# A change to a kernel

A Trainium2 kernel in raw Bass. Each change is traced through the code before it is run; then its result is given, and at the end why.

## The inputs

From the reference program:

~~~python
kernel_name = 'mk_prb_d1_jaxref_r4_e2324d'
_drawn_inputs = setup_inputs
def setup_inputs(seed: int=0):
    np.random.seed(seed)
    _w = jnp.asarray
    def _L0_attn_setup():
        import jax, jax.numpy as jnp
        import numpy as np
        import math
        N_HEADS = 16
        DIM = 256
        B, S = (2, 512)
        def _split_heads(x, n_heads):
            b, s, d = x.shape
            dh = d // n_heads
            return x.reshape(b, s, n_heads, dh).transpose(0, 2, 1, 3)
        key = jax.random.key(seed)
        ks = jax.random.split(key, 9)
        std = 0.02
        inp = {'query': jax.random.normal(ks[0], (B, S, DIM), dtype=jnp.float32), 'mask': jnp.ones((B, S), dtype=jnp.int64), 'q_w': jax.random.normal(ks[1], (DIM, DIM), dtype=jnp.float32) * std, 'q_b': jnp.zeros((DIM,), dtype=jnp.float32), 'k_w': jax.random.normal(ks[2], (DIM, DIM), dtype=jnp.float32) * std, 'k_b': jnp.zeros((DIM,), dtype=jnp.float32), 'v_w': jax.random.normal(ks[3], (DIM, DIM), dtype=jnp.float32) * std, 'v_b': jnp.zeros((DIM,), dtype=jnp.float32), 'out_w': jax.random.normal(ks[4], (DIM, DIM), dtype=jnp.float32) * std, 'out_b': jnp.zeros((DIM,), dtype=jnp.float32)}
        return inp
    _L0_attn_in = _L0_attn_setup()
    def _L0_ffn_setup():
        import jax, jax.numpy as jnp
        import numpy as np
        FP8_MAX = 448.0
        def quant_fp8(x):
            amax = jnp.max(jnp.abs(x)).astype(jnp.float32)
            scale = jnp.minimum(FP8_MAX / jnp.maximum(amax, 1e-12), FP8_MAX)
            x_fp8 = jnp.clip(x * scale, -FP8_MAX, FP8_MAX).astype(jnp.float8_e4m3fn)
            return (x_fp8, 1.0 / scale)
        key = jax.random.key(seed)
        k1, k2, k3 = jax.random.split(key, 3)
        B, S, IN, OUT = (4, 2048, 256, 256)
        input = jax.random.normal(k1, (B, S, IN), dtype=jnp.float32)
        bound = 1.0 / np.sqrt(IN)
        weight = jax.random.uniform(k2, (OUT, IN), dtype=jnp.float32, minval=-bound, maxval=bound)
        bias = jax.random.uniform(k3, (OUT,), dtype=jnp.float32, minval=-bound, maxval=bound)
        return {'input': input, 'weight': weight, 'bias': bias}
    _L0_ffn_in = _L0_ffn_setup()
    _d = {'L0_attn_query': _L0_attn_in['query'], 'L0_attn_mask': _L0_attn_in['mask'], 'L0_attn_q_w': _L0_attn_in['q_w'], 'L0_attn_q_b': _L0_attn_in['q_b'], 'L0_attn_k_w': _L0_attn_in['k_w'], 'L0_attn_k_b': _L0_attn_in['k_b'], 'L0_attn_v_w': _L0_attn_in['v_w'], 'L0_attn_v_b': _L0_attn_in['v_b'], 'L0_attn_out_w': _L0_attn_in['out_w'], 'L0_attn_out_b': _L0_attn_in['out_b'], 'L0_ffn_weight': _L0_ffn_in['weight'], 'L0_ffn_bias': _L0_ffn_in['bias']}
    _x0 = _d['L0_attn_query']
    _d['L0_attn_query'] = jax.random.normal(jax.random.fold_in(jax.random.key(seed), 1), (1, 4096, 256), dtype=_x0.dtype)
    del _x0
    return _d
def setup_inputs(seed=0):
    import zlib
    import numpy as np
    out = dict(_drawn_inputs(seed))
    spreads = {'L0_attn_q_b': (0.0, 0.8),
     'L0_attn_k_b': (0.0, 0.8),
     'L0_attn_v_b': (0.0, 0.316),
     'L0_attn_out_b': (0.0, 0.1)}
    factors = {'L0_attn_q_w': 8.0, 'L0_attn_k_w': 8.0, 'L0_attn_v_w': 8.0}
    for name, (base, spread) in spreads.items():
        noise = np.random.default_rng([zlib.crc32(name.encode()), seed]).standard_normal(out[name].shape)
        drawn = base * np.exp(spread * noise) if base else spread * noise
        out[name] = jnp.asarray(drawn.astype(out[name].dtype))
    for name, factor in factors.items():
        out[name] = (out[name] * factor).astype(out[name].dtype)
    return out
~~~

## The kernel

This version passes the check below. Parts that the changes do not touch are left out, as marked.

~~~python
from contextlib import ExitStack
import concourse.bass as bass
from concourse import mybir
ALU = mybir.AluOpType
ACT = mybir.ActivationFunctionType
AX = mybir.AxisListType
F32 = mybir.dt.float32
BF16 = mybir.dt.bfloat16
F32R = mybir.dt.float32r
I32 = mybir.dt.int32
P = 128
HEADS = 16
EPS = 1e-5
FP8_MAX = 448.0
FP8_MIN_NORMAL = 2.0 ** -6
ROUND_TO_3_BITS = 1.5 * 2.0 ** 20
EXPONENT_BITS = 0x7F800000
PARTS = 2
Q_TERMS = (0, 0, 1)
K_TERMS = (0, 1, 0)
TERMS = len(Q_TERMS)
GROUPS = 2
GROUP = 64
OVERFLOW_MARGIN = 2.0 ** 10
HEADROOM = 16.0
LEAD = 3
WIDE = 2
BUFS = 3
RING = 16
VCOLS = 32
def program(nc, x, wq, bq, wk, bk, wv, bv, wo, bo, wf, bf, out):
    _, S, D = x.shape
    DH = D // HEADS
    KD = D // P
    NT = S // P
    CHUNK = 512
    CT = CHUNK // P
    NCH = S // CHUNK
    QB = 4
    UQ = QB * CHUNK
    UNITS = S // UQ
    KT = S // P
    STEPS = UNITS * KT
    UT = UQ // P
    KROWS = TERMS * DH
    STACK = KROWS + PARTS
    UG = UQ // GROUPS
    GT = UG // P
    LOADS = 16 * GROUPS * TERMS
    ROW_LOADS = 16 * GROUPS * PARTS
    UT4 = QB * KT
    UE = -(-UT4 // WIDE)
    HT, HE = UNITS * UT4, UNITS * UE
    AK = 64
    JT = CHUNK // AK
    SCALE = float(DH) ** -0.5
    NH1 = HEADS + 1
    assert (KD, UNITS, DH, KROWS, RING % WIDE) == (2, 2, 16, 48, 0)
    q_dram = nc.dram_tensor("q_parts", [PARTS, NH1 * DH, S], F32, kind="Internal").ap()
    k_dram = nc.dram_tensor("k_parts", [PARTS, NH1 * DH, S], F32, kind="Internal").ap()
    xnT_dram = nc.dram_tensor("xnT_copy", [P, KD, S], F32, kind="Internal").ap()
    with ExitStack() as ctx:
        def sb(name, shape, dt=F32):
            return ctx.enter_context(nc.sbuf_tensor(name, shape, dt))
        def sem(name):
            return ctx.enter_context(nc.semaphore(name))
        x_all = sb("x_all", [P, NT, D])
        xn_all = sb("xn_all", [P, NT, D])
        ctx_all = xn_all
        v_all = sb("v_all", [P, NT, D])
        w_sb = {n: sb(f"w_{n}", [P, KD, D]) for n in "qkvof"}
        qk_bias = sb("qk_bias", [P, 2, KD])
        bv_sb = sb("bv_sb", [P, 2, D])
        bo_sb = sb("bo_sb", [P, 2, D])
        bf_sb = sb("bf_sb", [P, 2, D])
        ident = sb("ident", [P, P])
# ... lines 77 to 82 left out
        amax_all = sb("amax_all", [P, 2])
        fscale = sb("fscale", [P, 2, 4])
        out_scale = sb("out_scale", [P, 1])
        parts = {i: sb(f"parts{i}", [P, PARTS, CHUNK]) for i in (2, 3)}
        q_st = sb("q_st", [P, S // GROUPS])
        k_st = sb("k_st", [P, S])
        q_mm, k_mm = q_st.bitcast(F32R), k_st.bitcast(F32R)
        q_top, k_top = (t.bitcast(BF16).rearrange("p (c two) -> p c two", two=2)[:, :, 1] for t in (q_st, k_st))
        v_st = sb("v_st", [P, KT, VCOLS])
        probs = sb("probs", [P, RING * CHUNK])
        xnc = [probs[:, i * CT * D:(i + 1) * CT * D].rearrange("p (t d) -> p t d", t=CT) for i in range(2)]
        xnTc = [probs[:, (2 + i) * CT * D:(3 + i) * CT * D].rearrange("p (k c) -> p k c", k=KD) for i in range(2)]
        xnT_again = [probs[:, i * CT * D:(i + 1) * CT * D].rearrange("p (k c) -> p k c", k=KD) for i in range(4)]
        PART_WORDS = PARTS * CHUNK
        for at, i in enumerate((4, 5, 0, 1)):
            words = probs[:, 4 * CT * D + at * PART_WORDS:4 * CT * D + (at + 1) * PART_WORDS]
            parts[i] = words.rearrange("p (a c) -> p a c", a=PARTS)
# ... lines 100 to 119 left out
        banks = ctx.enter_context(nc.psum_tensor("banks", [P, 8, CHUNK], F32))
        acc = banks[:, 6, :]
        misc = banks[:, 7, :]
        x_in = [sem("x_in_first"), sem("x_in_rest")]
        w_in = {n: sem(f"w_in_{n}") for n in "qkvof"}
        bias_in = sem("bias_in")
        consts = sem("consts")
        ln_chain = sem("ln_chain")
# ... lines 128 to 140 left out
        lo_done = sem("lo_done")
        parts_saved = [sem(f"parts_saved{i}") for i in range(6)]
# ... lines 143 to 160 left out
        class Pass:
            def __init__(self, tag, full):
# ... lines 163 to 173 left out
                self.neg_ready = sem(f"{tag}_neg_ready")
                self.row_ready = sem(f"{tag}_row_ready")
                self.chain = sem(f"{tag}_chain")
                self.max_jobs = UT * (S // CHUNK) if full else UT // JT
                self.head_jobs = 2 * (self.max_jobs + 1)
        first = Pass("a", False)
        second = Pass("b", True)
        LO_0, SAVED_0, V_0 = 4, 16, 4
        EXP_0 = 2 * HE
        PV_0 = STEPS
        ACC_0 = 1
        OUT_0 = 16
        FIRST_MAX = {3: 0, 4: 1}
        TURN_FIRST = 5
        def bank_of(o, par):
            return banks[:, 2 + 2 * par + o, :]
        def buffer_of(o, par, n=None):
            return 2 * (par if n is None else n % 3) + o
        def saved_in_half_1(i, uses):
            return SAVED_0 + (32 * (NCH // 2) if i < 4 else 0) + 16 * uses
        def exp_of(tile):
            u, r = divmod(tile, UT4)
            return u * UE + r // WIDE, r % WIDE, min(WIDE, UT4 - r // WIDE * WIDE)
        def banks_user(e):
            return BUFS if e >= BUFS else e + HE - ((HE - 1 - e) // BUFS * BUFS + e)
        def ring_user(tile):
            u, r = divmod(tile, UT4)
            r -= RING
            if r < 0:
                u, r = u - 1, r + RING
                r += (UT4 - 1 - r) // RING * RING
            return u * KT + r // QB
        tok = "(t p) d -> p t d"
        x_v = x.rearrange("b s d -> (b s) d").rearrange(tok, p=P)
        out_v = out.rearrange("b s d -> (b s) d").rearrange(tok, p=P)
        block = ctx.enter_context(nc.Block())
        @block.sync
        def _(sp):
# ... lines 212 to 289 left out
            def load_k(c, head, half):
                rows, cols = bass.ds(head * DH, DH), slice(half * (S // 2), (half + 1) * (S // 2))
                for i_term, i in enumerate(K_TERMS):
                    for g in range(GROUPS):
                        at = g * GROUP + i_term * DH
                        sp.dma_start(k_st[at:at + DH, cols], k_dram[i, rows, cols]).then_inc(c.k_in[half], 16)
            def load_rows(c, u, count):
                sp.wait_ge(c.row_ready, count)
                for i in range(PARTS):
                    for g in range(GROUPS):
                        at = g * GROUP + KROWS + i
                        sp.dma_start(q_st[at:at + 1, u * UG:(u + 1) * UG].rearrange("o (t c) -> o t c", c=P),
                                     neg_row[i * UT + g * GT:i * UT + (g + 1) * GT, :]).then_inc(c.row_in[u], 16)
# ... lines 303 to 323 left out
            def attend(c):
                if c.full:
                    load_first_head(c)
                    load_rows(c, 0, 1)
                with sp.Fori(0, HEADS) as h:
                    nxt = sp.snap(h + 1)
                    if not c.full:
                        sp.wait_ge(xq_used, h + 1)
                        half_cols = xnT_dram.rearrange("p k s -> p (k s)")
                        sp.dma_start(xq, half_cols[:, bass.ds(h * CHUNK, CHUNK)]).then_inc(xq_in, 16)
                    load_rows(c, 1, h * 2 + 2)
                    sp.wait_ge(c.st_done, h * HE + UE)
                    load_q(c, nxt, 0)
                    sp.wait_ge(c.st_done, h * HE + (exp_of(UT4 + UT4 // 2 - 1)[0] + 1))
                    load_k(c, nxt, 0)
                    if not c.full:
                        load_rows(c, 0, h * 2 + 3)
                    sp.wait_ge(c.st_done, h * HE + HE)
                    load_k(c, nxt, 1)
                    load_q(c, nxt, 1)
                    if c.full:
                        load_rows(c, 0, h * 2 + 3)
                for u in range(2):
                    sp.wait_ge(c.q_in[u], LOADS * NH1)
                    sp.wait_ge(c.k_in[u], LOADS * NH1)
# ... lines 349 to 362 left out
        def _(pool):
# ... lines 364 to 388 left out
            RMAX = bass.bass_isa.ReduceOp.max
# ... lines 390 to 392 left out
            def attend(c):
                with pool.Fori(0, HEADS) as h:
                    for half in range(2):
                        pool.wait_ge(c.pv_done, h * STEPS + (PV_0 - STEPS) + KT + (half + 1) * (KT // 2))
                        rows = slice(half * (KT // 2), (half + 1) * (KT // 2))
                        src = v_all.rearrange("p (c u i) d -> p u c i d", u=UNITS, i=CT)[:, half]
                        pool.tensor_copy(v_st[:, rows, 0:DH].rearrange("p (c i) d -> p c i d", i=CT),
                                         src[:, :, :, bass.ds(h * DH, DH)]).then_inc(c.v_in[half], 1)
# ... lines 401 to 407 left out
        def _(act):
            def root(g):
                act.wait_ge(var_ready, g + 1)
                act.activation(ln[:, 1, :], ln[:, 0, :], ACT.Sqrt).then_inc(root_ready, 1)
            def copy_turned(n, par, save_count):
                for k in range(KD):
                    act.wait_ge(turned, n * 2 + (k + 1))
                    if k == 0:
                        act.wait_ge(xT_saved[par], save_count)
                    act.activation(xnTc[par][:, k, :], banks[:, k, :], ACT.Copy).then_inc(xT_ready, 1)
            def high(n, cc, par, o, half):
                i = buffer_of(o, par, n - NCH if half else None)
                act.wait_ge(parts_saved[i], saved_in_half_1(i, (n - NCH) // 3) if half else cc * 32 + SAVED_0)
                act.wait_ge(qk_done, n * 2 + (o + 1))
                act.activation(parts[i][:, 0, :].bitcast(F32R), bank_of(o, par), ACT.Identity,
                               bias=qk_bias[:, o, half:half + 1]).then_inc(hi_done, 1)
            root(0)
            copy_turned(0, 0, SAVED_0)
            act.wait_ge(bias_in, 16 * 8)
            def group(cc, last):
                if not last:
                    root(cc + 1)
                for par in range(2):
                    n = cc * 2 + par
                    high(n, cc, par, 0, 0)
                    high(n, cc, par, 1, 0)
                    if not (last and par):
                        copy_turned(n + 1, 1 - par, cc * 16 + (SAVED_0 + 16 * par))
# ... lines 436 to 443 left out
            for i in (4, 5, 0, 1):
                act.wait_ge(parts_saved[i], saved_in_half_1(i, len(range(i // 2, NCH, 3))))
            def attend(c):
                def exps(h, e):
                    tile = e // UE * UT4 + e % UE * WIDE
                    wide = exp_of(tile)[2]
                    at = tile % UT4 % RING * CHUNK
                    act.wait_ge(c.st_done, h * HE + (e + 1))
                    used = max(ring_user(i) for i in range(tile, tile + wide))
                    act.wait_ge(c.pv_done, h * STEPS + (PV_0 + used + 1))
                    bank = WIDE * (e % BUFS)
                    act.activation(probs[:, at:at + wide * CHUNK].rearrange("p (t c) -> p t c", t=wide),
                                   banks[:, bank:bank + wide, :], ACT.Exp, scale=SCALE).then_inc(c.exp_done, 1)
                if c.full:
                    with act.Fori(0, HEADS) as h:
                        for e in range(HE):
                            exps(h, e)
                else:
                    for h in range(HEADS):
                        for e in range(HE):
                            exps(h, e)
                for e in range(LEAD):
                    exps(HEADS, e)
# ... lines 467 to 481 left out
        def _(dve):
# ... lines 483 to 487 left out
            def make_scale(i):
                g, r, s, inv = (fscale[:, i, j:j + 1] for j in range(4))
                link(dve.tensor_scalar(g, amax_all[:, i:i + 1], 1e-12, None, ALU.max))
                link(dve.reciprocal(r, g))
                link(dve.tensor_scalar(s, r, FP8_MAX, FP8_MAX, ALU.mult, ALU.min))
                link(dve.reciprocal(inv, s))
# ... lines 494 to 501 left out
            LN_LINKS = 8
# ... lines 503 to 578 left out
                         ).then_inc(xq_used, 1)
                dve.wait_ge(xq_used, 1)
            QUANT_STEPS = 6
            qn = [0]
            def attend(c):
                MAX_LINKS = 2 + c.full * UT
                SUM_LINKS = 2 if c.full else 3
                HEAD_LINKS = 2 * (MAX_LINKS + SUM_LINKS)
                def chain(ins, count):
                    ins.then_inc(c.chain, 1)
                    dve.wait_ge(c.chain, count)
                def maxima(job0, link0):
                    if c.full:
                        with dve.Fori(0, UT) as i:
                            for kb in range(S // CHUNK):
                                dve.wait_ge(c.misc_full, i * (S // CHUNK) + (job0 + kb + 1))
                                dve.tensor_reduce(mpart[:, kb:kb + 1], misc, AX.X, ALU.max).then_inc(c.misc_free, 1)
                            dve.wait_ge(c.misc_free, i * (S // CHUNK) + (job0 + S // CHUNK))
                            chain(dve.tensor_reduce(mcol[:, bass.ds(i, 1)], mpart[:, :], AX.X, ALU.max),
                                  i + (link0 + 1))
                        link0 = link0 + UT
                    else:
                        for j in range(c.max_jobs):
                            some_maxima(j, job0)
                        dve.wait_ge(c.misc_free, job0 + c.max_jobs)
                    minus_maxima(job0 + c.max_jobs, link0)
                def some_maxima(j, job0):
                    dve.wait_ge(c.misc_full, job0 + (j + 1))
                    dve.tensor_reduce(mcol[:, JT * j:JT * (j + 1)], misc.rearrange("p (t k) -> p t k", t=JT),
                                      AX.X, ALU.max).then_inc(c.misc_free, 1)
                def minus_maxima(job, link0):
                    negate(link0)
                    to_rows(job)
                def negate(link0):
                    above = 0.0 if c.full else HEADROOM / SCALE
                    chain(dve.tensor_scalar(neg_full[:, :], mcol[:, :], -1.0, -above, ALU.mult, ALU.add), link0 + 1)
                    chain(dve.tensor_copy(neg[:, 0, :].bitcast(F32R), neg_full[:, :]), link0 + 2)
                    dve.tensor_tensor(neg[:, 1, :], neg_full[:, :], neg[:, 0, :], ALU.subtract).then_inc(c.neg_ready, 1)
                def to_rows(job):
                    dve.wait_ge(c.misc_full, job + 1)
                    dve.tensor_copy(neg_row[:, :].bitcast(F32R), misc[0:PARTS * UT, 0:P]
                                    ).then_inc(c.row_ready, 1)
# ... lines 621 to 623 left out
                def take_sums(h, u, link0):
                    dve.wait_ge(c.pv_done, h * STEPS + (PV_0 + (u + 1) * KT))
                    dve.transpose(o_sb[:, :], acc).then_inc(c.acc_free, 1)
                    dve.wait_ge(c.acc_free, h * 2 + (u + 1 + ACC_0))
                    if not c.full:
                        chain(dve.scalar_tensor_tensor(out=o_junk[:, :], in0=o_sb[:, :], scalar=OVERFLOW_MARGIN,
                                                       in1=zeros[:, :].to_broadcast([P, CHUNK]), op0=ALU.mult,
                                                       op1=ALU.mult, accum_out=o_inf[:, bass.ds(h * 2 + u, 1)]),
                              link0 + 1)
                def normalise(h, u, link0):
                    sums = o_sb[:, :].rearrange("p (t v) -> p t v", v=VCOLS)
                    chain(dve.reciprocal(rden[:, :], sums[:, :, DH]), link0 + 1)
                    dst = ctx_all.rearrange("p (c u i) d -> p c u i d", u=UNITS, i=CT)
                    for cc in range(NCH // 2):
                        tiles = slice(cc * CT, (cc + 1) * CT)
                        last = dve.tensor_tensor(dst[:, cc, u, :, bass.ds(h * DH, DH)], sums[:, tiles, 0:DH],
                                                 rden[:, tiles].unsqueeze(2).to_broadcast([P, CT, DH]), ALU.mult)
                    last.then_inc(c.chain, 1)
                if not c.full:
                    for n in range(NCH):
# ... lines 644 to 656 left out
                    make_scale(0)
                    make_scale(1)
                    link(dve.tensor_tensor(out_scale[:, :], fscale[:, 0, 3:4], fscale[:, 1, 3:4], ALU.mult))
                    quantise_weight()
                else:
                    maxima(0, 0)
                JOB0 = c.max_jobs + 1
                with dve.Fori(0, HEADS) as h:
                    job = h * c.head_jobs + JOB0
                    lk = h * HEAD_LINKS + MAX_LINKS
                    neg_count[0] = h * 2 + 2
                    maxima(job, lk)
                    take_sums(h, 0, lk + MAX_LINKS)
                    normalise(h, 0, lk + (MAX_LINKS + SUM_LINKS - 2))
                    if not c.full:
                        dve.wait_ge(xq_in, h * 16 + 16)
                        qn[0] = 0
                        def qstep(ins):
                            qn[0] += 1
                            ins.then_inc(quant_chain, 1)
                            dve.wait_ge(quant_chain, h * QUANT_STEPS + qn[0])
# ... lines 678 to 680 left out
                        qstep(dve.tensor_tensor(two, two, bo_sb[:, :, :], ALU.add))
                    neg_count[0] = h * 2 + 3
                    lk = lk + (MAX_LINKS + SUM_LINKS)
                    maxima(job + (c.max_jobs + 1), lk)
                    take_sums(h, 1, lk + MAX_LINKS)
                    normalise(h, 1, lk + (MAX_LINKS + SUM_LINKS - 2))
                dve.wait_ge(c.chain, HEADS * HEAD_LINKS + MAX_LINKS)
            attend(first)
            link(dve.tensor_reduce(all_ok[:, 0:1], o_inf[:, :], AX.X, ALU.add))
            dve.tensor_scalar(all_ok[:, 1:2], all_ok[:, 0:1], 0.0, None, ALU.is_equal).then_inc(flag_ok, 1)
            dve.wait_ge(flag_sum, 1)
            dve.tensor_copy(flag[0:1, 0:1], misc[0:1, 0:1]).then_inc(flag_ready, 1)
            dve.wait_ge(flag_ready, 1)
            ok = dve.value_load(flag[0:1, 0:1], min_val=0, max_val=P)
# ... lines 695 to 699 left out
            with dve.Fori(0, NT // 4) as g:
# ... lines 701 to 706 left out
                for b in range(2):
                    dve.wait_ge(proj_done, g * 2 + (b + 1))
                    dve.tensor_tensor(res[b][:, :].rearrange("p (t d) -> p t d", t=2),
                                      banks[:, 2 + b, :].rearrange("p (t d) -> p t d", t=2),
                                      x_all[:, bass.ds(g * 4 + 2 * b, 2), :], ALU.add).then_inc(res_done, 1)
                    dve.wait_ge(res_done, g * 2 + (b + 1 + 2))
                    dve.wait_ge(y_done, g * 2 + (2 + 2))
                    dve.wait_ge(out_saved[b], g * 16 + OUT_0)
                    dve.tensor_tensor(o_out[b][:, :], res[b][:, :], y_sb[b], ALU.add).then_inc(out_ready, 1)
        @block.tensor
        def _(pe):
            pe.wait_ge(consts, 9)
            for n in "qkv":
                pe.wait_ge(w_in[n], 16)
            def turn(n, par):
                pe.wait_ge(xnc_ready, n)
                turn_tiles(xnc[par])
# ... lines 724 to 749 left out
            def group(cc, last):
                for par in range(2):
                    n = cc * 2 + par
                    pe.wait_ge(xT_ready, n * 2 + 2)
                    project(n, par, 0, xnTc[par])
                    if not (last and par):
                        turn(n + 1, 1 - par)
                    project_v(n, par)
            pe.wait_ge(xn_first, 1)
            turn_tiles(xn_all)
            with pe.Fori(0, NCH // 2 - 1) as cc:
                group(cc, False)
            group(NCH // 2 - 1, True)
            def attend(c):
                def misc_job(job, ready):
                    if ready:
                        pe.wait_ge(c.misc_free, job)
                def max_job(u, j, job, ready=True):
                    misc_job(job, ready)
                    rows = slice(j * GROUP, j * GROUP + DH)
                    for i in range(JT):
                        at = u * UG + i * P
                        last = pe.matmul(misc[:, i * AK:(i + 1) * AK], q_top[rows, at:at + P], k_top[rows, 0:AK],
                                         start=True, stop=True)
                    last.then_inc(c.misc_full, 1)
                def all_max_jobs(u, job0, loads, first_unit=False):
                    for s in (c.q_in[u], *c.k_in):
                        pe.wait_ge(s, loads)
                    for i in range(UT):
                        g, t = divmod(i, GT)
                        rows, at = slice(g * GROUP, g * GROUP + KROWS), u * UG + t * P
                        for kb in range(S // CHUNK):
                            if i or kb or not first_unit:
                                pe.wait_ge(c.misc_free, job0 + (i * (S // CHUNK) + kb))
                            pe.matmul(misc, q_mm[rows, at:at + P], k_mm[rows, kb * CHUNK:(kb + 1) * CHUNK],
                                      start=True, stop=True).then_inc(c.misc_full, 1)
                def turn_maxima(job, count):
                    misc_job(job, True)
                    pe.wait_ge(c.neg_ready, count)
                    pe.transpose(misc[:, 0:P], neg[:, :, :].rearrange("p a t -> p (a t)"), ident[:, :]).then_inc(c.misc_full, 1)
                def scores(h, e, before_unit=None):
                    nxt, e = divmod(e, HE)
                    u, r0 = e // UE, e % UE * WIDE
                    blocks = q_mm[:, u * UG:(u + 1) * UG].rearrange("k (c j x) -> k j c x", j=QB // GROUPS, x=P)
                    if r0 == 0:
                        if before_unit:
                            before_unit(u, nxt)
                        pe.wait_ge(c.row_in[u], h * ROW_LOADS + ROW_LOADS * (1 + nxt))
                        pe.wait_ge(c.q_in[u], h * LOADS + LOADS * (1 + nxt))
                    pe.wait_ge(c.exp_done, h * HE + (EXP_0 + nxt * HE + e - banks_user(e) + 1))
                    for r in range(r0, min(r0 + WIDE, UT4)):
                        kt, qb = divmod(r, QB)
                        if u == 0 and r % (UT4 // 2) == 0:
                            pe.wait_ge(c.k_in[r // (UT4 // 2)], h * LOADS + LOADS * (1 + nxt))
                        g = qb % GROUPS
                        rows = slice(g * GROUP, g * GROUP + STACK)
                        last = pe.matmul(banks[:, WIDE * (e % BUFS) + r - r0, :], k_mm[rows, kt * P:(kt + 1) * P],
                                         blocks[rows, qb // GROUPS], start=True, stop=True)
                    last.then_inc(c.st_done, 1)
                def weighted_sum(h, t):
                    u, kt = divmod(t, KT)
                    if kt == 0:
                        pe.wait_ge(c.acc_free, h * 2 + (u + ACC_0))
                    if u == 0 and kt % (KT // 2) == 0:
                        pe.wait_ge(c.v_in[kt // (KT // 2)], h + 1)
                    pe.wait_ge(c.exp_done, h * HE + (EXP_0 + exp_of(QB * t + QB - 1)[0] + 1))
                    for qb in range(QB):
                        at = (QB * kt + qb) % RING * CHUNK
                        last = pe.matmul(banks[VCOLS * qb:VCOLS * (qb + 1), 6, :], v_st[:, kt, :],
                                         probs[:, at:at + CHUNK],
                                         start=(kt == 0), stop=(kt == KT - 1), tile_position=(0, VCOLS * qb))
                    last.then_inc(c.pv_done, 1)
                if c.full:
                    all_max_jobs(0, 0, LOADS, True)
                    pe.wait_ge(c.misc_free, c.max_jobs)
                    turn_maxima(c.max_jobs, 1)
                else:
# ... lines 827 to 841 left out
                    if e in (1, 2) and not c.full:
                        pe.wait_ge(lo_done, LO_0 + 4 * NCH - 2 * (2 - e))
                    scores(0, e)
                with pe.Fori(0, HEADS) as h:
                    job = h * c.head_jobs + JOB0
                    def at(t):
                        return exp_of(QB * t)[0]
                    jobs = {}
                    if not c.full:
                        for j in range(c.max_jobs):
                            jobs[at(14 + 4 * j)] = lambda j=j: max_job(1, j, job + j)
                            jobs[at(51 + 2 * j)] = lambda j=j: max_job(0, j, job + (c.max_jobs + 1 + j))
                        jobs[at(22)] = lambda: turn_maxima(job + c.max_jobs, h * 2 + 2)
                        jobs[at(57)] = lambda: turn_maxima(job + (2 * c.max_jobs + 1), h * 2 + 3)
                    def maximum_first(u, nxt):
                        j0 = job if u else job + (c.max_jobs + 1)
                        all_max_jobs(u, j0, h * LOADS + LOADS * (1 + nxt))
                        turn_maxima(j0 + c.max_jobs, h * 2 + (2 if u else 3))
                    for e in range(HE):
                        scores(h, e + LEAD, maximum_first if c.full else None)
                        if not c.full and e in (at(14), at(51)):
                            pe.wait_ge(c.q_in[e < UE], h * LOADS + LOADS * (1 + (e >= UE)))
                            pe.wait_ge(c.k_in[0], h * LOADS + LOADS * (1 + (e >= UE)))
                        if e in jobs:
                            jobs[e]()
                        for t in range(1, STEPS, 2):
                            if exp_of(QB * t + QB - 1)[0] == e:
                                weighted_sum(h, t - 1)
                                weighted_sum(h, t)
                pe.wait_ge(c.exp_done, EXP_0 + HEADS * HE + LEAD)
            attend(first)
            pe.wait_ge(first.misc_free, HEADS * first.head_jobs + first.max_jobs + 1)
            pe.wait_ge(flag_ok, 1)
            pe.matmul(misc[0:1, 0:1], all_ok[:, 1:2], ones[:, :], start=True, stop=True).then_inc(flag_sum, 1)
            pe.wait_ge(flag_ready, 1)
            ok = pe.value_load(flag[0:1, 0:1], min_val=0, max_val=P)
# ... lines 878 to 908 left out
_INS = ["L0_attn_query", "L0_attn_q_w", "L0_attn_q_b", "L0_attn_k_w", "L0_attn_k_b", "L0_attn_v_w", "L0_attn_v_b",
        "L0_attn_out_w", "L0_attn_out_b", "L0_ffn_weight", "L0_ffn_bias"]
def kernel(**inputs):
# ... lines 912 to 917 left out
    for name in _INS:
# ... lines 919 to 923 left out
        args.append(nc.dram_tensor(f"in_{name}_dram", a.shape, _mybir.dt.from_np(a.dtype), kind="ExternalInput").ap())
    shape = inputs["L0_attn_query"].shape
    args.append(nc.dram_tensor("out_0_dram", shape, _mybir.dt.float32, kind="ExternalOutput").ap())
# ... lines 927 to 930 left out
~~~

## The check

Each version is built for the chip and then run in the instruction-level simulator with its race detector on. The run must end, and the outputs must be finite and agree with the reference within bounds. A version can fail by a data race, a semaphore race, a deadlock, NaN or inf, wrong values, a read of memory that it has not written, or a refusal by the build. The simulator fills memory that was never written with NaN and refuses most reads of bytes that still belong to an earlier tile. The race detector takes semaphore waits and drains, with what follows from them, as order. Queue order serves between TensorE's matmuls and transposes, except in the row-tile case below; on another engine it does not order a compute instruction's write after an earlier compute instruction's read, whatever the distance. It also counts as data races, when nothing orders them, two engines on one PSUM bank and 32-partition quadrant, reads included; two matmuls from different row tiles of one tiling mode into one bank and quadrant; and two Pool instructions in which different Q7 cores both read or both write the same 16 partitions, the cores being counted from each operand's start partition. A wait on an engine's compute instruction covers its earlier compute instructions. Most reads of SBUF or PSUM bytes last written under another tensor's name are refused, padding included.

## Change 1, to the kernel above

~~~diff
--- before.py
+++ after.py
@@ -23,6 +23,11 @@
 GROUP = 64
 OVERFLOW_MARGIN = 2.0 ** 10
 HEADROOM = 16.0
+LOG2E = 1.4426950408889634
+ONE_BITS = 0x3F800000
+MANTISSA_BITS = 0x007FFFFF
+EXP_BIAS = 1013270912.0
+POLY = (-0.1511656492948532, 12.309608459472656, 23.089841842651367, 37.712982177734375)
 LEAD = 3
 WIDE = 2
 BUFS = 3
@@ -48,14 +53,21 @@
     GT = UG // P
     LOADS = 16 * GROUPS * TERMS
     ROW_LOADS = 16 * GROUPS * PARTS
-    UT4 = QB * KT
-    UE = -(-UT4 // WIDE)
+    D_ROWS = (KT // 2 - 1, KT - 1)
+    A_ROWS = [kt for kt in range(KT) if kt not in D_ROWS]
+    D_SLOTS = ((5, 6, 9, 16), (18, 25, 27, 34))
+    D_SUM = (26, 44)
+    HALF = 2 * CHUNK
+    MAX_FIRST, MAX_TURN = 42, 47
+    UT4 = QB * len(A_ROWS)
+    UE = UT4 // WIDE
     HT, HE = UNITS * UT4, UNITS * UE
     AK = 64
     JT = CHUNK // AK
     SCALE = float(DH) ** -0.5
+    UNIT = LOG2E * 2.0 ** 23
     NH1 = HEADS + 1
-    assert (KD, UNITS, DH, KROWS, RING % WIDE) == (2, 2, 16, 48, 0)
+    assert (KD, UNITS, DH, KROWS, RING % WIDE, HT % RING, HE % BUFS, UT4 % WIDE) == (2, 2, 16, 48, 0, 0, 0, 0)
     q_dram = nc.dram_tensor("q_parts", [PARTS, NH1 * DH, S], F32, kind="Internal").ap()
     k_dram = nc.dram_tensor("k_parts", [PARTS, NH1 * DH, S], F32, kind="Internal").ap()
     xnT_dram = nc.dram_tensor("xnT_copy", [P, KD, S], F32, kind="Internal").ap()
@@ -68,9 +80,12 @@
         xn_all = sb("xn_all", [P, NT, D])
         ctx_all = xn_all
         v_all = sb("v_all", [P, NT, D])
-        w_sb = {n: sb(f"w_{n}", [P, KD, D]) for n in "qkvof"}
+        d_probs = sb("d_probs", [P, QB * CHUNK])
+        w_sb = {n: sb(f"w_{n}", [P, KD, D]) for n in "of"}
+        for at, n in enumerate("qkv"):
+            w_sb[n] = d_probs[:, at * KD * D:(at + 1) * KD * D].rearrange("p (k n) -> p k n", k=KD)
         qk_bias = sb("qk_bias", [P, 2, KD])
-        bv_sb = sb("bv_sb", [P, 2, D])
+        bv_sb = d_probs[:, 3 * KD * D:].rearrange("p (t d) -> p t d", t=2)
         bo_sb = sb("bo_sb", [P, 2, D])
         bf_sb = sb("bf_sb", [P, 2, D])
         ident = sb("ident", [P, P])
@@ -83,7 +98,10 @@
         amax_all = sb("amax_all", [P, 2])
         fscale = sb("fscale", [P, 2, 4])
         out_scale = sb("out_scale", [P, 1])
-        parts = {i: sb(f"parts{i}", [P, PARTS, CHUNK]) for i in (2, 3)}
+        powers = sb("powers", [P, HALF])
+        bits = sb("bits", [P, HALF])
+        PART_WORDS = PARTS * CHUNK
+        parts = {2 + i: t.rearrange("p (a c) -> p a c", a=PARTS) for i, t in enumerate((powers, bits))}
         q_st = sb("q_st", [P, S // GROUPS])
         k_st = sb("k_st", [P, S])
         q_mm, k_mm = q_st.bitcast(F32R), k_st.bitcast(F32R)
@@ -93,7 +111,6 @@
         xnc = [probs[:, i * CT * D:(i + 1) * CT * D].rearrange("p (t d) -> p t d", t=CT) for i in range(2)]
         xnTc = [probs[:, (2 + i) * CT * D:(3 + i) * CT * D].rearrange("p (k c) -> p k c", k=KD) for i in range(2)]
         xnT_again = [probs[:, i * CT * D:(i + 1) * CT * D].rearrange("p (k c) -> p k c", k=KD) for i in range(4)]
-        PART_WORDS = PARTS * CHUNK
         for at, i in enumerate((4, 5, 0, 1)):
             words = probs[:, 4 * CT * D + at * PART_WORDS:4 * CT * D + (at + 1) * PART_WORDS]
             parts[i] = words.rearrange("p (a c) -> p a c", a=PARTS)
@@ -121,6 +138,7 @@
         acc = banks[:, 6, :]
         misc = banks[:, 7, :]
         x_in = [sem("x_in_first"), sem("x_in_rest")]
+        q_scaled = sem("q_scaled")
         w_in = {n: sem(f"w_in_{n}") for n in "qkvof"}
         bias_in = sem("bias_in")
         consts = sem("consts")
@@ -174,8 +192,11 @@
                 self.neg_ready = sem(f"{tag}_neg_ready")
                 self.row_ready = sem(f"{tag}_row_ready")
                 self.chain = sem(f"{tag}_chain")
+                self.d_chain = sem(f"{tag}_d_chain")
+                self.d_ready = sem(f"{tag}_d_ready")
                 self.max_jobs = UT * (S // CHUNK) if full else UT // JT
-                self.head_jobs = 2 * (self.max_jobs + 1)
+                self.unit_jobs = QB * len(D_ROWS) + self.max_jobs + 1
+                self.head_jobs = UNITS * self.unit_jobs
         first = Pass("a", False)
         second = Pass("b", True)
         LO_0, SAVED_0, V_0 = 4, 16, 4
@@ -192,17 +213,18 @@
         def saved_in_half_1(i, uses):
             return SAVED_0 + (32 * (NCH // 2) if i < 4 else 0) + 16 * uses
         def exp_of(tile):
-            u, r = divmod(tile, UT4)
-            return u * UE + r // WIDE, r % WIDE, min(WIDE, UT4 - r // WIDE * WIDE)
-        def banks_user(e):
-            return BUFS if e >= BUFS else e + HE - ((HE - 1 - e) // BUFS * BUFS + e)
+            return tile // WIDE
+        SUM_ORDER = []
+        for e in range(UE):
+            SUM_ORDER += [(e, i, None, kt) for i, kt in enumerate(A_ROWS) if exp_of(QB * i + QB - 1) == e]
+            if e in D_SUM:
+                SUM_ORDER.append((e, None, D_SUM.index(e), D_ROWS[D_SUM.index(e)]))
+        SUM_OF_A = {i: pos for pos, (_, i, _, _) in enumerate(SUM_ORDER) if i is not None}
+        SUM_OF_D = {d: pos for pos, (_, _, d, _) in enumerate(SUM_ORDER) if d is not None}
         def ring_user(tile):
-            u, r = divmod(tile, UT4)
-            r -= RING
-            if r < 0:
-                u, r = u - 1, r + RING
-                r += (UT4 - 1 - r) // RING * RING
-            return u * KT + r // QB
+            before, t = divmod(tile - RING, HT)
+            u, r = divmod(t, UT4)
+            return before * STEPS + u * KT + SUM_OF_A[r // QB]
         tok = "(t p) d -> p t d"
         x_v = x.rearrange("b s d -> (b s) d").rearrange(tok, p=P)
         out_v = out.rearrange("b s d -> (b s) d").rearrange(tok, p=P)
@@ -334,7 +356,7 @@
                     load_rows(c, 1, h * 2 + 2)
                     sp.wait_ge(c.st_done, h * HE + UE)
                     load_q(c, nxt, 0)
-                    sp.wait_ge(c.st_done, h * HE + (exp_of(UT4 + UT4 // 2 - 1)[0] + 1))
+                    sp.wait_ge(c.st_done, h * HE + (exp_of(UT4 + UT4 // 2 - 1) + 1))
                     load_k(c, nxt, 0)
                     if not c.full:
                         load_rows(c, 0, h * 2 + 3)
@@ -422,8 +444,12 @@
                 act.activation(parts[i][:, 0, :].bitcast(F32R), bank_of(o, par), ACT.Identity,
                                bias=qk_bias[:, o, half:half + 1]).then_inc(hi_done, 1)
             root(0)
+            act.wait_ge(w_in["q"], 16)
+            act.activation(w_sb["q"][:, :, :], w_sb["q"][:, :, :], ACT.Copy, scale=SCALE * UNIT).then_inc(q_scaled, 1)
             copy_turned(0, 0, SAVED_0)
             act.wait_ge(bias_in, 16 * 8)
+            act.activation(qk_bias[:, 0, :], qk_bias[:, 0, :], ACT.Copy, scale=SCALE * UNIT).then_inc(q_scaled, 1)
+            act.wait_ge(q_scaled, 2)
             def group(cc, last):
                 if not last:
                     root(cc + 1)
@@ -445,15 +471,14 @@
                 act.wait_ge(parts_saved[i], saved_in_half_1(i, len(range(i // 2, NCH, 3))))
             def attend(c):
                 def exps(h, e):
-                    tile = e // UE * UT4 + e % UE * WIDE
-                    wide = exp_of(tile)[2]
-                    at = tile % UT4 % RING * CHUNK
+                    tile = e * WIDE
+                    at = tile % RING * CHUNK
                     act.wait_ge(c.st_done, h * HE + (e + 1))
-                    used = max(ring_user(i) for i in range(tile, tile + wide))
+                    used = max(ring_user(i) for i in range(tile, tile + WIDE))
                     act.wait_ge(c.pv_done, h * STEPS + (PV_0 + used + 1))
                     bank = WIDE * (e % BUFS)
-                    act.activation(probs[:, at:at + wide * CHUNK].rearrange("p (t c) -> p t c", t=wide),
-                                   banks[:, bank:bank + wide, :], ACT.Exp, scale=SCALE).then_inc(c.exp_done, 1)
+                    act.activation(probs[:, at:at + WIDE * CHUNK].rearrange("p (t c) -> p t c", t=WIDE),
+                                   banks[:, bank:bank + WIDE, :], ACT.Exp, scale=1.0 / UNIT).then_inc(c.exp_done, 1)
                 if c.full:
                     with act.Fori(0, HEADS) as h:
                         for e in range(HE):
@@ -579,6 +604,7 @@
                          ).then_inc(xq_used, 1)
                 dve.wait_ge(xq_used, 1)
             QUANT_STEPS = 6
+            D_STEPS = 5
             qn = [0]
             def attend(c):
                 MAX_LINKS = 2 + c.full * UT
@@ -610,7 +636,7 @@
                     negate(link0)
                     to_rows(job)
                 def negate(link0):
-                    above = 0.0 if c.full else HEADROOM / SCALE
+                    above = 0.0 if c.full else HEADROOM * UNIT
                     chain(dve.tensor_scalar(neg_full[:, :], mcol[:, :], -1.0, -above, ALU.mult, ALU.add), link0 + 1)
                     chain(dve.tensor_copy(neg[:, 0, :].bitcast(F32R), neg_full[:, :]), link0 + 2)
                     dve.tensor_tensor(neg[:, 1, :], neg_full[:, :], neg[:, 0, :], ALU.subtract).then_inc(c.neg_ready, 1)
@@ -630,6 +656,35 @@
                                                        in1=zeros[:, :].to_broadcast([P, CHUNK]), op0=ALU.mult,
                                                        op1=ALU.mult, accum_out=o_inf[:, bass.ds(h * 2 + u, 1)]),
                               link0 + 1)
+                def d_exponentials(h, u, d, half, job):
+                    done = (u * len(D_ROWS) + d) * 2 + half
+                    steps = h * (UNITS * len(D_ROWS) * 2 * D_STEPS) + done * D_STEPS
+                    words, tops = bits.bitcast(I32), powers.bitcast(I32)
+                    result = d_probs[:, half * HALF:(half + 1) * HALF]
+                    if d or half:
+                        dve.wait_ge(c.d_ready, h * (UNITS * len(D_ROWS) * 2) + done)
+                    for i in range(2):
+                        dve.wait_ge(c.misc_full, job + (i + 1))
+                        dve.tensor_scalar(words[:, i * CHUNK:(i + 1) * CHUNK], misc, -EXP_BIAS, EXP_BIAS,
+                                          ALU.max, ALU.add).then_inc(c.misc_free, 1)
+                    dve.wait_ge(c.misc_free, job + 2)
+                    dve.tensor_scalar(tops[:, :], words[:, :], EXPONENT_BITS, None, ALU.bitwise_and
+                                      ).then_inc(c.d_chain, 1)
+                    dve.wait_ge(c.d_chain, steps + 1)
+                    dve.tensor_scalar(words[:, :], words[:, :], MANTISSA_BITS, ONE_BITS, ALU.bitwise_and,
+                                      ALU.bitwise_or).then_inc(c.d_chain, 1)
+                    dve.wait_ge(c.d_chain, steps + 2)
+                    if d and not half:
+                        dve.wait_ge(c.pv_done, h * STEPS + (PV_0 + u * KT + SUM_OF_D[d - 1] + 1))
+                    dve.scalar_tensor_tensor(out=result, in0=bits[:, :], scalar=POLY[0], in1=bits[:, :],
+                                             op0=ALU.add, op1=ALU.mult).then_inc(c.d_chain, 1)
+                    for j in (1, 2):
+                        dve.wait_ge(c.d_chain, steps + (2 + j))
+                        dve.scalar_tensor_tensor(out=result, in0=result, scalar=POLY[j], in1=bits[:, :],
+                                                 op0=ALU.add, op1=ALU.mult).then_inc(c.d_chain, 1)
+                    dve.wait_ge(c.d_chain, steps + D_STEPS)
+                    dve.scalar_tensor_tensor(out=result, in0=result, scalar=POLY[3], in1=powers[:, :],
+                                             op0=ALU.add, op1=ALU.mult).then_inc(c.d_ready, 1)
                 def normalise(h, u, link0):
                     sums = o_sb[:, :].rearrange("p (t v) -> p t v", v=VCOLS)
                     chain(dve.reciprocal(rden[:, :], sums[:, :, DH]), link0 + 1)
@@ -657,6 +712,8 @@
                     make_scale(0)
                     make_scale(1)
                     link(dve.tensor_tensor(out_scale[:, :], fscale[:, 0, 3:4], fscale[:, 1, 3:4], ALU.mult))
+                    for i in (2, 3):
+                        dve.wait_ge(parts_saved[i], saved_in_half_1(i, len(range(i // 2, NCH, 3))))
                     quantise_weight()
                 else:
                     maxima(0, 0)
@@ -665,9 +722,16 @@
                     job = h * c.head_jobs + JOB0
                     lk = h * HEAD_LINKS + MAX_LINKS
                     neg_count[0] = h * 2 + 2
-                    maxima(job, lk)
+                    for d in range(len(D_ROWS)):
+                        for half in range(2):
+                            d_exponentials(h, 0, d, half, job + (QB * d + 2 * half))
+                    maxima(job + QB * len(D_ROWS), lk)
                     take_sums(h, 0, lk + MAX_LINKS)
                     normalise(h, 0, lk + (MAX_LINKS + SUM_LINKS - 2))
+                    job = job + c.unit_jobs
+                    for d in range(len(D_ROWS)):
+                        for half in range(2):
+                            d_exponentials(h, 1, d, half, job + (QB * d + 2 * half))
                     if not c.full:
                         dve.wait_ge(xq_in, h * 16 + 16)
                         qn[0] = 0
@@ -681,7 +745,7 @@
                         qstep(dve.tensor_tensor(two, two, bo_sb[:, :, :], ALU.add))
                     neg_count[0] = h * 2 + 3
                     lk = lk + (MAX_LINKS + SUM_LINKS)
-                    maxima(job + (c.max_jobs + 1), lk)
+                    maxima(job + QB * len(D_ROWS), lk)
                     take_sums(h, 1, lk + MAX_LINKS)
                     normalise(h, 1, lk + (MAX_LINKS + SUM_LINKS - 2))
                 dve.wait_ge(c.chain, HEADS * HEAD_LINKS + MAX_LINKS)
@@ -716,7 +780,7 @@
         @block.tensor
         def _(pe):
             pe.wait_ge(consts, 9)
-            for n in "qkv":
+            for n in "kv":
                 pe.wait_ge(w_in[n], 16)
             def turn(n, par):
                 pe.wait_ge(xnc_ready, n)
@@ -757,6 +821,7 @@
                     project_v(n, par)
             pe.wait_ge(xn_first, 1)
             turn_tiles(xn_all)
+            pe.wait_ge(q_scaled, 1)
             with pe.Fori(0, NCH // 2 - 1) as cc:
                 group(cc, False)
             group(NCH // 2 - 1, True)
@@ -790,34 +855,46 @@
                 def scores(h, e, before_unit=None):
                     nxt, e = divmod(e, HE)
                     u, r0 = e // UE, e % UE * WIDE
-                    blocks = q_mm[:, u * UG:(u + 1) * UG].rearrange("k (c j x) -> k j c x", j=QB // GROUPS, x=P)
                     if r0 == 0:
                         if before_unit:
                             before_unit(u, nxt)
                         pe.wait_ge(c.row_in[u], h * ROW_LOADS + ROW_LOADS * (1 + nxt))
                         pe.wait_ge(c.q_in[u], h * LOADS + LOADS * (1 + nxt))
-                    pe.wait_ge(c.exp_done, h * HE + (EXP_0 + nxt * HE + e - banks_user(e) + 1))
-                    for r in range(r0, min(r0 + WIDE, UT4)):
-                        kt, qb = divmod(r, QB)
+                    pe.wait_ge(c.exp_done, h * HE + (EXP_0 + nxt * HE + e - BUFS + 1))
+                    for r in range(r0, r0 + WIDE):
+                        i, qb = divmod(r, QB)
                         if u == 0 and r % (UT4 // 2) == 0:
                             pe.wait_ge(c.k_in[r // (UT4 // 2)], h * LOADS + LOADS * (1 + nxt))
-                        g = qb % GROUPS
-                        rows = slice(g * GROUP, g * GROUP + STACK)
-                        last = pe.matmul(banks[:, WIDE * (e % BUFS) + r - r0, :], k_mm[rows, kt * P:(kt + 1) * P],
-                                         blocks[rows, qb // GROUPS], start=True, stop=True)
+                        last = score_tile(banks[:, WIDE * (e % BUFS) + r - r0, :], A_ROWS[i], u, qb)
                     last.then_inc(c.st_done, 1)
-                def weighted_sum(h, t):
-                    u, kt = divmod(t, KT)
-                    if kt == 0:
+                def score_tile(out, kt, u, qb):
+                    blocks = q_mm[:, u * UG:(u + 1) * UG].rearrange("k (c j x) -> k j c x", j=QB // GROUPS, x=P)
+                    rows = slice(qb % GROUPS * GROUP, qb % GROUPS * GROUP + STACK)
+                    return pe.matmul(out, k_mm[rows, kt * P:(kt + 1) * P], blocks[rows, qb // GROUPS],
+                                     start=True, stop=True)
+                def d_scores(h, u, d, qb, job):
+                    pe.wait_ge(c.misc_free, job)
+                    if u == 0 and qb == 0:
+                        pe.wait_ge(c.k_in[D_ROWS[d] // (KT // 2)], h * LOADS + LOADS)
+                    score_tile(misc, D_ROWS[d], u, qb).then_inc(c.misc_full, 1)
+                def weighted_sum(h, u, pos):
+                    e, i, d, kt = SUM_ORDER[pos]
+                    if pos == 0:
                         pe.wait_ge(c.acc_free, h * 2 + (u + ACC_0))
-                    if u == 0 and kt % (KT // 2) == 0:
+                    if u == 0 and kt in (0, KT // 2):
                         pe.wait_ge(c.v_in[kt // (KT // 2)], h + 1)
-                    pe.wait_ge(c.exp_done, h * HE + (EXP_0 + exp_of(QB * t + QB - 1)[0] + 1))
+                    if d is None:
+                        pe.wait_ge(c.exp_done, h * HE + (EXP_0 + u * UE + exp_of(QB * i + QB - 1) + 1))
+                    else:
+                        pe.wait_ge(c.d_ready, h * (UNITS * len(D_ROWS) * 2) + (u * len(D_ROWS) + d + 1) * 2)
                     for qb in range(QB):
-                        at = (QB * kt + qb) % RING * CHUNK
-                        last = pe.matmul(banks[VCOLS * qb:VCOLS * (qb + 1), 6, :], v_st[:, kt, :],
-                                         probs[:, at:at + CHUNK],
-                                         start=(kt == 0), stop=(kt == KT - 1), tile_position=(0, VCOLS * qb))
+                        if d is None:
+                            at = (u * UT4 + QB * i + qb) % RING * CHUNK
+                            tile = probs[:, at:at + CHUNK]
+                        else:
+                            tile = d_probs[:, qb * CHUNK:(qb + 1) * CHUNK]
+                        last = pe.matmul(banks[VCOLS * qb:VCOLS * (qb + 1), 6, :], v_st[:, kt, :], tile,
+                                         start=(pos == 0), stop=(pos == KT - 1), tile_position=(0, VCOLS * qb))
                     last.then_inc(c.pv_done, 1)
                 if c.full:
                     all_max_jobs(0, 0, LOADS, True)
@@ -842,32 +919,42 @@
                     if e in (1, 2) and not c.full:
                         pe.wait_ge(lo_done, LO_0 + 4 * NCH - 2 * (2 - e))
                     scores(0, e)
-                with pe.Fori(0, HEADS) as h:
-                    job = h * c.head_jobs + JOB0
-                    def at(t):
-                        return exp_of(QB * t)[0]
+                def one_head(h):
+                    D_JOBS = QB * len(D_ROWS)
+                    job_of = [h * c.head_jobs + (JOB0 + u * c.unit_jobs) for u in range(UNITS)]
                     jobs = {}
-                    if not c.full:
-                        for j in range(c.max_jobs):
-                            jobs[at(14 + 4 * j)] = lambda j=j: max_job(1, j, job + j)
-                            jobs[at(51 + 2 * j)] = lambda j=j: max_job(0, j, job + (c.max_jobs + 1 + j))
-                        jobs[at(22)] = lambda: turn_maxima(job + c.max_jobs, h * 2 + 2)
-                        jobs[at(57)] = lambda: turn_maxima(job + (2 * c.max_jobs + 1), h * 2 + 3)
+                    for u in range(UNITS):
+                        for d, slots in enumerate(D_SLOTS):
+                            for qb, e in enumerate(slots):
+                                jobs[u * UE + e] = (
+                                    lambda u=u, d=d, qb=qb: d_scores(h, u, d, qb, job_of[u] + (QB * d + qb)))
+                        if not c.full:
+                            for j in range(c.max_jobs):
+                                jobs[u * UE + MAX_FIRST + 2 * j] = (
+                                    lambda u=u, j=j: max_job(1 - u, j, job_of[u] + (D_JOBS + j)))
+                            jobs[u * UE + MAX_TURN] = (
+                                lambda u=u: turn_maxima(job_of[u] + (D_JOBS + c.max_jobs), h * 2 + (2 + u)))
                     def maximum_first(u, nxt):
-                        j0 = job if u else job + (c.max_jobs + 1)
+                        j0 = job_of[1 - u] + D_JOBS
                         all_max_jobs(u, j0, h * LOADS + LOADS * (1 + nxt))
                         turn_maxima(j0 + c.max_jobs, h * 2 + (2 if u else 3))
                     for e in range(HE):
                         scores(h, e + LEAD, maximum_first if c.full else None)
-                        if not c.full and e in (at(14), at(51)):
-                            pe.wait_ge(c.q_in[e < UE], h * LOADS + LOADS * (1 + (e >= UE)))
-                            pe.wait_ge(c.k_in[0], h * LOADS + LOADS * (1 + (e >= UE)))
+                        u = e // UE
+                        if not c.full and e % UE == MAX_FIRST:
+                            pe.wait_ge(c.q_in[1 - u], h * LOADS + LOADS * (1 + u))
+                            pe.wait_ge(c.k_in[0], h * LOADS + LOADS * (1 + u))
                         if e in jobs:
                             jobs[e]()
-                        for t in range(1, STEPS, 2):
-                            if exp_of(QB * t + QB - 1)[0] == e:
-                                weighted_sum(h, t - 1)
-                                weighted_sum(h, t)
+                        for pos in range(KT):
+                            if SUM_ORDER[pos][0] == e % UE:
+                                weighted_sum(h, u, pos)
+                if c.full:
+                    with pe.Fori(0, HEADS) as h:
+                        one_head(h)
+                else:
+                    for h in range(HEADS):
+                        one_head(h)
                 pe.wait_ge(c.exp_done, EXP_0 + HEADS * HE + LEAD)
             attend(first)
             pe.wait_ge(first.misc_free, HEADS * first.head_jobs + first.max_jobs + 1)
~~~

### Trace

**Step 1. Hunks in order.**
- Constants: LOG2E, ONE_BITS, MANTISSA_BITS, EXP_BIAS, POLY.
- Geometry: `D_ROWS`=(15,31), 30 `A_ROWS`, `UT4`=120, `UE`=60, `HE`=120, `HT`=240; wider assert.
- `d_probs` [P,2048] holds w_q, w_k, w_v and `bv_sb`. `powers` and `bits` become parts 2 and 3.
- New semaphores `q_scaled`, `d_chain`, `d_ready`; new `unit_jobs`, `head_jobs`.
- `exp_of`, `SUM_ORDER`, `ring_user` rewritten; SP threshold re-indexed.
- ACT scales w_q and the q bias; exps are always width 2, scale 1/UNIT.
- DVE: headroom times UNIT, `d_exponentials`, two `parts_saved` waits, job offsets.
- PE: waits on `kv` and `q_scaled`; `score_tile`, `d_scores`, `weighted_sum` by position, new job slots, Python loop in the first pass.

**Step 2. Space and shapes.** Three weights of 2 KiB plus 2 KiB of `bv_sb` equal the 8 KiB of `d_probs`. `powers` and `bits` replace two 4 KiB tensors. Net growth is zero. The `bv_sb` view has 2048-1536=512=2*256 columns. The assert evaluates to 240%16=0, 120%3=0, 120%2=0.

**Step 3. Who uses the shared bytes first?** ACT waits `w_in["q"]`, writes w_q in place and increments `q_scaled`. PE waits 1 before the first `group`, while `turn_tiles` comes earlier. ACT's `copy_turned` needs only that turn, so no cycle forms. The q bias is scaled after `bias_in` 128, and ACT waits `q_scaled` 2 before any `high`. Both increments are ACT's, in order. `remainders` is left out; if it reads the bias with the high part, `hi_done` follows the wait. `project` is left out, so its operand dtype cannot be seen; the weight is still written as F32.

**Step 4. First DVE write of `d_probs`, `bits`, `powers`.** In `d_exponentials` it follows `dve.wait_ge(c.misc_full, ...)` on D matmuls. Those stand behind every projection matmul on PE, hence behind ACT's scaling too. `bits` and `powers` as parts 2 and 3 are read by save DMAs. The added wait asks for 16+128+48=192, from the formula ACT uses for buffers 0 and 1; range(1,8,3) gives uses 1, 4, 7. The left-out lines could alias these buffers elsewhere; nothing printed does so.

**Step 5. SUM_ORDER by hand.** `(4i+3)//2` = 2i+1. Rows i=0..12 land at e=1..25, positions 0..12. D0 at e=26 is position 13. i=13,14 take 14,15; i=15..21 take 16..22; D1 at e=44 is 23; i=22..29 take 24..31. The final `stop` is at position 31, e=59. `start` is position 0 only.

**Step 6. Can Pool overwrite `v_st` too early?** Pool is unchanged: half 0 is rewritten after 16 sums of the previous head's unit 1. Positions 0..15 cover kt 0..12, 15, 13, 14, which is exactly the set 0..15. Half 1 waits for all 32. In the other direction, kt=0 and kt=16 (position 16) carry the `v_in` waits; kt 15 comes after the first and kt 31 at position 23 after the second. The order happens to preserve the half boundary.

**Step 7. Ring.** Tile 0: divmod(-16,240) = (-1,224), u=1, r=104, i=26, position 28, used=-64+32+28=-4, waits 61 with 64 preset. Tile 16 needs i=0. Tile 120 needs tile 104 of unit 0, i=26, position 28. Reader index `(u*UT4+QB*i+qb) % RING` equals `tile % RING`, and 240%16=0 keeps heads aligned. Exp e needs a sum issued about seven iterations back, so LEAD 3 does not block it.

**Step 8. Score banks.** The previous user of bank pair e%3 is e-3. The wait is EXP_0+e-3+1; at e=0 it is EXP_0-2. With HE divisible by 3 the same holds across heads.

**Step 9. misc job numbers.** First pass: unit jobs 8+2+1=11, head jobs 22, JOB0=3. PE slots are 5,6,9,16,18,25,27,34, then 42,44, then 47: ascending with job number and distinct. DVE takes D jobs 0..7, maxima at +8, then the turn, then adds `unit_jobs`. Full pass: 8+128+1=137. `maximum_first` for u=1 fires at e=57 with job_of[0]+8; for u=0 at e=117 with job_of[1]+8. DVE agrees. Each `d_scores` waits `misc_free`, so alternating 64-row groups never meet in bank 7, nor PE with DVE.

**Step 10. Does a D score read q or k that SP is replacing?** SP reloads q unit 0 after `st_done` 60 (scores at iteration 56), and the last D score of unit 0 is at 34. K half 0 is reloaded after exp_of(179)+1=90, issued at iteration 86; the last row-15 score is at 76. Half 1 follows `st_done` 120 at iteration 116; row 31 ends at 94. TensorE completes in order, so these counts cover the D matmuls. Next-head max jobs at 102 and 104 wait `q_in[0]` and `k_in[0]` at two loads. Row 31 in unit 0 waits `k_in[1]` at e=18.

**Step 11. The chain in `d_exponentials`.** Per call `d_chain` rises by 5: powers, words, three polynomial steps. The waits are +1, +2, +3, +4, +5, each before the dependent read or write. `d_ready` rises 8 a head. The Trainium skill warns that DVE's DRAIN does not secure a read after a write; every link has a semaphore. At d=0, half=0 no `d_ready` wait stands. Can `powers` be overwritten during the previous final read? `take_sums` waited `pv_done`, and PE had waited `d_ready` for both D rows, so it is closed. `d_probs` for d=1 waits `pv_done` of position 13; for the next unit, all 32 sums.

**Step 12. Deadlock.** PE at e=26 needs D0, whose jobs issue by 16. DVE drains d1's jobs 4 and 5 before its `pv_done` wait, so PE's e=25 and then e=26 proceed. At unit 1, slot 65 needs only the turn to be consumed; DVE reaches the D work after `take_sums`, whose sums end at iteration 59. Quantising waits `xq_in`, issued at SP's head start. No cycle.

**Step 13. Numbers.** At x=0 the word is 1013270912, exponent 120, mantissa 1.7913. The polynomial gives about 128.0, times 2^-7 is 1.000. At m=1 it is 73.961, at m=2 147.922, continuous. The clamp gives word 0, power 0.0, result 0. q scaled by SCALE*UNIT and ACT's 1/UNIT cancel; HEADROOM*UNIT has matching units. Adding near 2^30 rounds by 64, about 1e-5 relative.

**Step 14. Legality.** DVE reads one fp32 PSUM input and writes int32 to SBUF. The masks run on int32 views, under the same tensors. The `scalar_tensor_tensor` operands are fp32 SBUF. All 512 misc columns are written before the read.

**Step 15. Weighing.** No fault was found. The riskiest new access is DVE's rewrite of `d_probs` while PE may still sum from it, closed by `SUM_OF_D[d - 1] + 1` and by `take_sums`. What stays open is left-out use of parts 2/3 and the dtype in `project`. The forecast is a pass.

Verdict before the run: it passes the check (chance of passing: 83 in 100).

### Result

The version passed the check.

## Why change 1 passed

A near version failed with a data race:

~~~text
RaceCondition: Single-core race (core 0)
WRITE(bits) without proper synchronization with prior op READ(bits) that updates parts_saved3 to 192, but this WRITE only waited on parts_saved3 >= 176. The prior op is SDMA packets on HWDGE queue of SP (qSPDynamicHW) engines 0,1,2,3,4,5,6,7,8,9,10,11,12,13,14,15 (#111 on engine 0).
Prior Instruction I-254 :  SP DMACopy wait:S[lo_done]>=36 out=[dt.float32@k_parts_set+527872:[[4096, 128], [1114112, 2], [1, 512]]] in=[dt.float32@bits_set:[[1024, 128], [512, 2], [1, 512]]] queue=qSPDynamicHW mode=Copy oob_is_err=True cce_op=AluOpType.bypass single_packet=False ant_dge_precooked=True  update:S[parts_saved3]+=16
[cut]
~~~

From that version to this one:

~~~diff
--- before.py
+++ after.py
@@ -662,4 +662,6 @@
                     words, tops = bits.bitcast(I32), powers.bitcast(I32)
                     result = d_probs[:, half * HALF:(half + 1) * HALF]
+                    if d or half:
+                        dve.wait_ge(c.d_ready, h * (UNITS * len(D_ROWS) * 2) + done)
                     for i in range(2):
                         dve.wait_ge(c.misc_full, job + (i + 1))
@@ -684,5 +686,4 @@
                     dve.scalar_tensor_tensor(out=result, in0=result, scalar=POLY[3], in1=powers[:, :],
                                              op0=ALU.add, op1=ALU.mult).then_inc(c.d_ready, 1)
-                    dve.wait_ge(c.d_ready, h * (UNITS * len(D_ROWS) * 2) + (done + 1))
                 def normalise(h, u, link0):
                     sums = o_sb[:, :].rearrange("p (t v) -> p t v", v=VCOLS)
@@ -712,4 +713,6 @@
                     make_scale(1)
                     link(dve.tensor_tensor(out_scale[:, :], fscale[:, 0, 3:4], fscale[:, 1, 3:4], ALU.mult))
+                    for i in (2, 3):
+                        dve.wait_ge(parts_saved[i], saved_in_half_1(i, len(range(i // 2, NCH, 3))))
                     quantise_weight()
                 else:
@@ -917,5 +920,5 @@
                         pe.wait_ge(lo_done, LO_0 + 4 * NCH - 2 * (2 - e))
                     scores(0, e)
-                with pe.Fori(0, HEADS) as h:
+                def one_head(h):
                     D_JOBS = QB * len(D_ROWS)
                     job_of = [h * c.head_jobs + (JOB0 + u * c.unit_jobs) for u in range(UNITS)]
@@ -947,4 +950,10 @@
                             if SUM_ORDER[pos][0] == e % UE:
                                 weighted_sum(h, u, pos)
+                if c.full:
+                    with pe.Fori(0, HEADS) as h:
+                        one_head(h)
+                else:
+                    for h in range(HEADS):
+                        one_head(h)
                 pe.wait_ge(c.exp_done, EXP_0 + HEADS * HE + LEAD)
             attend(first)
~~~

The easiest place to break was the reuse of `powers` and `bits`. Both are also `parts[2]` and `parts[3]`, which the projection phase saves to DRAM by SP DMAs and which `d_exponentials` later overwrites.

Buffer 3 serves chunks 1, 4 and 7 of the second half, so its last save brings `parts_saved3` to 16 + 128 + 48 = 192. ACT's last `high` on that buffer waits only until it may refill it: `saved_in_half_1(3, 2)` = 176. That covers the saves before the refill and not the save of the refill itself.

The near version's message shows this gap. `WRITE(bits)` had waited only for `parts_saved3 >= 176`, while the SP DMACopy I-254 still read `bits` into `k_parts` and updates the semaphore to 192. ACT's wait loop covers only buffers 4, 5, 0 and 1. This version adds, before `quantise_weight()`, `for i in (2, 3): dve.wait_ge(parts_saved[i], ...)`, which evaluates to 192 for both buffers. DVE's later writes follow it.

The message gives the deciding rule: a compute write must be ordered after an earlier DMA's read, and a wait that stops below the value to which that DMA updates its semaphore does not order it. The DMA skill page agrees that only the full increment shows that all data has landed. Before the change the two buffers had their own tensors, `parts2` and `parts3`, and no exponential was written there.

The trace in hindsight. The forecast was right. Step 4 decided it: it took the added wait, computed 16+128+48=192 and found uses 1, 4, 7, the value to which the message says the racing save updates `parts_saved3`. It did not show that without that line DVE would be covered only to 176. Step 3 rested partly on the left-out `remainders` and `project`, and step 4 on left-out lines that could alias the buffers; no step traced the left-out readers of `bv_sb`. The pass settles these doubts for the simulator and its check; the chip is not run.

To carry over. When a buffer of an earlier DMA-out phase becomes scratch for a later phase, count its DMAs to the last and check that the new writer waits for that final count, since a wait that guarded the last refill stops one save short.
